# Cross-attention with layer normalisation, then a low-rank GELU feed-forward, both residual

A Trainium2 kernel in raw Bass, and a series of changes to it. Each change is traced through the code, then its result is given.

The kernel takes the 4,096 rows of x through 16 attention blocks of 256 rows and then 8 feed-forward blocks of 512 rows, with the attention result held in DRAM as `y_between`. Each engine runs its own program: PE transposes and multiplies, mostly in three passes over high and low float32r parts; ACT makes most of the high parts and evaluates exp and GELU; DVE normalises, clips, reduces and makes low parts; Pool does elementwise work; SP issues most DMAs. The blocks are software-pipelined: while block n is scored, PE transposes the probabilities of block n - 1, projects the queries of block n + 1, projects the output of block n - 2 and transposes the normalised rows of block n + 2. In the attention phase `ps_s` holds the scores, and the banks B4 to B7 are shared by most of the other products and transposes. Only counting semaphores order the engines, so every reuse of a bank or buffer needs a wait on a count that implies its previous readers have finished.

## The inputs

The reference program's inputs, by name, type and shape:

~~~text
x: float32 [2, 2048, 512]
ctx_768: float32 [2, 77, 384]
L0_xattn_Wq: float32 [512, 512]
L0_xattn_bq: float32 [512]
L0_xattn_Wk: float32 [384, 512]
L0_xattn_bk: float32 [512]
L0_xattn_Wv: float32 [384, 512]
L0_xattn_bv: float32 [512]
L0_xattn_Wo: float32 [512, 512]
L0_xattn_bo: float32 [512]
L0_ffn_U1: float32 [512, 128]
L0_ffn_V1: float32 [128, 2048]
L0_ffn_b1: float32 [2048]
L0_ffn_U2: float32 [2048, 128]
L0_ffn_V2: float32 [128, 512]
L0_ffn_b2: float32 [512]
~~~

## The kernel

This version passes the check below. Parts that the changes do not touch are left out, as marked.

~~~python
import concourse.bass as bass
from concourse import mybir
from contextlib import ExitStack
F32 = mybir.dt.float32
F32R = mybir.dt.float32r
ALU = mybir.AluOpType
ACT = mybir.ActivationFunctionType
AX = mybir.AxisListType
P = 128
B, S, D = 2, 2048, 512
KV, CKV = 77, 384
H = 16
DH = D // H
GH = P // DH
G = H // GH
GW = GH * KV
HKV = H * KV
NCH = -(-HKV // P)
KD = D // P
KC = CKV // P
R, FF = 128, 2048
NFF = FF // P
EPS = 1e-5
CLAMP = 10000.0
SCALE = DH ** -0.5
HALF = P // 2
TAIL = HALF // GH
TA = 256
NA = B * S // TA
TPB = S // P
TB = 512
UB = TB // P
NB = B * S // TB
def num(j, b, d=0):
    return 2 * j + (b + d)
def there(total, j, b, d):
    return not isinstance(j, int) or 0 <= 2 * j + b + d < total
def shift(j, b, d):
    return j + (b + d) // 2, (b + d) % 2
def is_block(n, j, b):
    return isinstance(j, int) and 2 * j + b == n
def until(eng, sem, value):
    if not isinstance(value, int) or value > 0:
        eng.wait_ge(sem, value)
def pairs(total, body):
    for j in range(total // 2 + 1):
        body(j)
def xattn_ffn(nc, x, ctx, wq, bq, wk, bk, wv, bv, wo, bo, u1, v1, b1, u2, v2, b2, out):
    x_t = x.rearrange("b (t p) d -> (b t) p d", p=P)
    y_dram = nc.dram_tensor("y_between", [B * S, D], F32).ap()
# ... lines 51 to 54 left out
    with stack:
        def sb(name, shape, dt=F32):
            return stack.enter_context(nc.sbuf_tensor(name, shape, dt))
        def sem(name):
            return stack.enter_context(nc.semaphore(name))
# ... lines 60 to 121 left out
        bank = [stack.enter_context(nc.psum_tensor(f"bank{i}", [P, 512], F32)) for i in range(4, 8)]
        ps_s = stack.enter_context(nc.psum_tensor("ps_s", [P, 4, 512], F32))
# ... lines 124 to 161 left out
        PASSES = ((0, 0), (0, 1), (1, 0))
        def tile_row(j, b, u):
            return 2 * j + (b * TPB + u)
        block = stack.enter_context(nc.Block())
        wq_half = lambda w, half: w[:, :, half * D // 2:(half + 1) * D // 2]
        TURNS, DOWNS = (4, 6, 8, 10), (5, 7, 9, 11)
        ADDS, STATS, NORMS = (1, 5, 9, 13), (5, 7, 9, 10), (12, 13, 14, 15)
        EARLY = 4
        def final(j, b, c):
            return is_block(NB - 1, j, b) and c == NFF - 1
        def early(j, b, c):
            return is_block(0, j, b) and c < EARLY
        @block.sync
        def _(sp):
            def held(value):
                return value if isinstance(value, int) else sp.snap(value)
            def load_x(j, b):
                jj, bb = j, b
                for u in range(2):
                    k = 2 * bb + u
                    row = held(tile_row(jj, bb, u))
                    until(sp, z_done, 2 * (2 * jj + bb - 2) + u + 1)
                    sp.dma_start(xa[:, k, :], x_t[row, :, :]).then_inc(in_x[k], 16)
# ... lines 185 to 194 left out
            load_x(1, 1)
            sp.wait_ge(v_copied, 2)
            sp.wait_ge(zeroed, 1)
            for r in range(2):
# ... lines 199 to 207 left out
            def load_ffn():
                sp.wait_ge(k_full, 1)
                sp.dma_start(v1_f, v1).then_inc(in_ffn, 16)
                sp.dma_start(u2_f, u2.rearrange("(k p) n -> p k n", p=P)).then_inc(in_ffn, 16)
                sp.dma_start(u1_f, u1.rearrange("(k p) n -> p k n", p=P)).then_inc(in_ffn, 16)
                sp.dma_start(v2_f, v2).then_inc(in_ffn, 16)
            def load_y(j, b):
                until(sp, outs[b], 16 * UB * (j - 1))
                if is_block(2, j, b):
                    sp.wait_ge(ffn_lo[3], 1)
                sp.dma_start(y_of(j, b), y_b[j + b * (S // TB), :, :, :]).then_inc(in_y[b], 16)
            def body(j):
                for b in range(2):
                    if is_block(0, j, b):
                        sp.wait_ge(wo_lo, 1)
                    if is_block(3, j, b):
                        load_ffn()
# ... lines 225 to 236 left out
                    if there(NA, j, b, -2):
                        for u in range(2):
                            k = 2 * b + u
                            row = held(tile_row(j - 1, b, u))
                            sp.wait_ge(y_done, 2 * num(j, b, -2) + u + 1)
                            sp.dma_start(y_t[row, :, :], xb[:, k, :]).then_inc(y_out[k], 16)
                    if there(NA, j, b, 0):
# ... lines 244 to 249 left out
            for k in range(4):
                sp.wait_ge(y_out[k], 16 * (NA // 2))
            def body2(j):
                for b in range(2):
                    if there(NB, j, b, 2):
                        load_y(j + 1, b)
                    if there(NB, j, b, -1):
                        jj, bb = shift(j, b, -1)
                        for t in range(UB):
                            row = UB * jj + (bb * TPB + t)
                            sp.wait_ge(o2_done, UB * num(j, b, -1) + t + 1)
                            sp.dma_start(out_t[row, :, :], y_of(jj, bb)[:, t, :])\
                              .then_inc(outs[bb], 16)
# ... lines 263 to 267 left out
        def _(pool):
# ... lines 269 to 290 left out
            pool.tensor_tensor(wo_r[:, 1, :, :], wo_f, wo_r[:, 0, :, :].bitcast(F32),
                               ALU.subtract).then_inc(wo_lo, 1)
            def heads(u):
                return sc[:, u, :].rearrange("p (h w) -> p h w", h=H)
            def subtract_max(j, b, u):
                k = 2 * b + u
                pool.wait_ge(s_max, 2 * num(j, b) + u + 1)
                pool.tensor_tensor(heads(u), heads(u),
                                   smax[:, k, :].unsqueeze(2).broadcast_to([P, H, KV]),
                                   ALU.subtract).then_inc(s_sub, 1)
# ... lines 301 to 311 left out
            def x_plus_bo(j, b, u):
                k = 2 * b + u
                if is_block(0, j, b) and u == 0:
                    pool.wait_ge(in_bo, 16)
                pool.wait_ge(in_xb[k], 16 * (j + 1))
                pool.tensor_tensor(xb[:, k, :], xb[:, k, :], bias_row[:, :], ALU.add).then_inc(xb_done, 1)
            def rstd2_of(j, b):
                n = 2 * j + b
                pool.wait_ge(mv2, UB * (n + 1))
                until(pool, z2_done, UB * n)
                pool.tensor_tensor(var_b[:, :, 0], mv_b[:, :, 1], eps_c[:, :], ALU.add).then_inc(var2, 1)
                pool.wait_ge(var2, n + 1)
                pool.tensor_tensor(rstd_b[:, :, 0], var_b[:, :, 0], mhalf[:, :], ALU.pow).then_inc(rstd2, 1)
# ... lines 325 to 347 left out
            def y_plus_b2(j, b, t):
                if is_block(0, j, b) and t == 0:
                    pool.wait_ge(in_b2, 16)
                pool.wait_ge(z2_done, UB * (2 * j + b) + t + 1)
                y = y_of(j, b)[:, t, :]
                pool.tensor_tensor(y, y, bias_row[:, :], ALU.add).then_inc(yb_done, 1)
            rstd2_of(0, 1)
            def body2(j):
                for b in range(2):
                    for c in range(NFF):
                        if c % 2 and there(NB, j, b, 0) and not final(j, b, c):
                            pool.wait_ge(h_hi_odd, 8 * num(j, b) + c // 2 + 1)
                            pool.tensor_tensor(hs[:, c % 4, 1, :], hg[:, c % 4, :],
                                               hs[:, c % 4, 0, :].bitcast(F32), ALU.subtract)\
                                .then_inc(h_lo_odd, 1)
                        if c == 11 and there(NB, j, b, 2):
                            rstd2_of(j + 1, b)
                        if c in ADDS and there(NB, j, b, 0):
                            y_plus_b2(j, b, ADDS.index(c))
# ... lines 367 to 369 left out
        def _(act):
            for row, v in ((0, bq), (G, bk), (2 * G, b1)):
                n = v.shape[0] // P
                act.dma_start(bias_f[row:row + n, :], v.rearrange("(g p) -> g p", p=P)).then_inc(in_bias, 16)
            act.dma_start(bias_row[:, :], bv.partition_broadcast(P)).then_inc(in_bv, 16)
            def turned_z(j, b):
                n = 2 * j + b
                for u in range(2):
                    bk_ = z_bank(j, b, u)
                    act.wait_ge(zt_full, 2 * n + u + 1)
                    act.activation(zt[:, 0, :, u * P:(u + 1) * P],
                                   bk_[:, :].rearrange("p (k t) -> p k t", k=KD), ACT.Copy).then_inc(zt_hi, 1)
            def q_copy(j, b, half):
                n = 2 * j + b
                act.wait_ge(q_full, 2 * n + half + 1)
                for i in range(2):
                    g = 2 * half + i
                    last = act.activation(qt[:, b, g, :], B4[:, i * TA:(i + 1) * TA], ACT.Identity,
                                          bias=bq_c[:, g:g + 1])
                last.then_inc(q_done, 1)
            for half in range(2):
                act.wait_ge(in_wq[half], 16)
                act.activation(wq_half(wq_r[:, 0, :, :], half), wq_half(wq_f, half), ACT.Copy).then_inc(wq_hi, 1)
                if half == 0:
                    turned_z(0, 0)
            act.wait_ge(bias_ready, 1)
            q_copy(0, 0, 0)
            act.wait_ge(in_wo, 16)
# ... lines 398 to 400 left out
            def copy_probs(j, b, u, parts):
                s = 2 * (2 * j + b) + u
                for part in parts:
                    c0, bk_ = 4 * part, (B5, B6, B5)[part]
                    nch = min(4, NCH - c0)
                    act.wait_ge(pt_full, 3 * s + (part + 1))
                    act.activation(pt[:, c0:c0 + nch, u * P:(u + 1) * P],
                                   bk_[:, 0:nch * P].rearrange("p (c t) -> p c t", c=nch),
                                   ACT.Copy).then_inc(pt_copied, 1)
            def exponent(j, b, u):
                act.wait_ge(s_sub, 2 * num(j, b) + u + 1)
                act.activation(sc[:, u, :], sc[:, u, :], ACT.Exp).then_inc(s_exp, 1)
            def heads_high(j, b):
                n = 2 * j + b
                act.wait_ge(pv_full, n + 1)
                for half, bk_ in ((0, B5), (1, B6)):
                    act.activation(ot[:, 0, half::2, :],
                                   bk_[:, :].rearrange("p (e t) -> p e t", e=2), ACT.Copy).then_inc(ot_hi, 1)
            def ffn_high(i):
                hi, src = ((u1_r[:, 0, :, :], u1_f), (v1_r[:, 0, :], v1_f), (v2_r[:, 0, :], v2_f),
                           (u2_r[:, 0, :, :], u2_f))[i]
                act.activation(hi, src, ACT.Copy).then_inc(ffn_hi[i], 1)
            def turned_z2(j, b, t):
                act.wait_ge(z2t_full, UB * (2 * j + b) + t + 1)
                act.activation(z2t[:, 0, :, t * P:(t + 1) * P],
                               z2_bank(j, b, t).rearrange("p (k t) -> p k t", k=KD),
                               ACT.Copy).then_inc(z2t_hi, 1)
            def p1_high(j, b):
                act.wait_ge(p1_full, 2 * j + b + 1)
                act.activation(p1t[:, b, 0, :], p1_bank(j, b)[:, :], ACT.Copy).then_inc(p1_hi, 1)
            def body(j):
                for b in range(2):
                    before, after = there(NA, j, b, -1), there(NA, j, b, 1)
                    for u in range(2):
                        if before:
                            copy_probs(*shift(j, b, -1), u, (0, 1))
                        if is_block(NA, j, b) and u == 0:
                            ffn_high(1)
                            p1_high(0, 0)
                        if after:
                            q_copy(*shift(j, b, 1), u)
                        if before:
                            copy_probs(*shift(j, b, -1), u, (2,))
                        if u == 0 and is_block(0, j, b):
                            act.wait_ge(v_copied, 2)
                            act.dma_start(bias_row[:, :], bo.partition_broadcast(P)).then_inc(in_bo, 16)
                        if u == 0 and there(NA, j, b, 0):
                            exponent(j, b, 0)
                    if there(NA, j, b, 2):
                        turned_z(j + 1, b)
                    if is_block(NA - 2, j, b):
                        act.wait_ge(q_full, 2 * NA)
                        act.wait_ge(in_ffn, 4 * 16)
# ... lines 454 to 466 left out
                    if before:
                        heads_high(*shift(j, b, -1))
                    if is_block(NA, j, b):
                        gelu(0, 0, 2)
# ... lines 471 to 474 left out
            def gelu(j, b, c):
# ... lines 476 to 479 left out
                if not isinstance(j, int) or n >= 4:
                    if c % 2:
                        act.wait_ge(h_lo_odd, 8 * num(j, b) + (c + 1) // 2 - 2)
                    else:
                        act.wait_ge(h_lo, 8 * num(j, b) + c // 2 - 1)
                act.activation(hg[:, c % 4, :], ps_s[:, c % 4, :], ACT.Gelu_apprx_tanh,
                               bias=b1_c[:, c:c + 1]).then_inc(h_gelu, 1)
            pairs(NA, body)
            def q2_high(j, b):
                act.wait_ge(u2_done, NFF * (2 * j + b + 1))
                act.activation(q2t[:, 0, :], (B4, B5)[b][:, :], ACT.Copy).then_inc(q2_hi, 1)
            def body2(j):
                for b in range(2):
                    for c in range(NFF):
                        if there(NB, j, b, 0):
                            n = NFF * num(j, b) + c
                            if not early(j, b, c):
                                gelu(j, b, c)
                            if c % 2:
                                if not isinstance(j, int) or n >= 4:
                                    act.wait_ge(u2_done, n - 3)
                                act.wait_ge(h_gelu, n + 1)
                                act.activation(hs[:, c % 4, 0, :], hg[:, c % 4, :], ACT.Copy)\
                                   .then_inc(h_hi_odd, 1)
                        if c == 3 and there(NB, j, b, -1):
                            q2_high(*shift(j, b, -1))
                        if c in TURNS and there(NB, j, b, 1):
                            turned_z2(*shift(j, b, 1), TURNS.index(c))
                        if c == 13 and there(NB, j, b, 1):
                            p1_high(*shift(j, b, 1))
            for j in range(NB // 2 + 1):
                body2(j)
        @block.vector
        def _(dve):
            def norm_stats(j, b, u):
                k = 2 * b + u
                n = 2 * (2 * j + b) + u
                dve.wait_ge(in_x[k], 16 * (j + 1))
                until(dve, z_done, n - 3)
                dve.bn_stats(stats[:, k, :], xa[:, k, :]).then_inc(stats_done, 1)
                dve.wait_ge(stats_done, n + 1)
                dve.memset(stall[:, :], 0.0)
                dve.bn_aggr(mv[:, k, :], stats[:, k, :]).then_inc(mv_done, 1)
            def norm_z(j, b):
                n = 2 * j + b
                dve.wait_ge(rstd_done, n + 1)
                for u in range(2):
                    k = 2 * b + u
                    until(dve, zt_full, 2 * n + u - 1)
                    dve.tensor_scalar(z[:, u, :], xa[:, k, :], mv[:, k, 0:1], rstd[:, k:k + 1],
                                      ALU.subtract, ALU.mult).then_inc(z_done, 1)
            def turned_z(j, b):
                n = 2 * j + b
                for u in range(2):
                    bk_ = z_bank(j, b, u)
                    dve.wait_ge(zt_hi, 2 * n + u + 1)
                    dve.tensor_tensor(zt[:, 1, :, u * P:(u + 1) * P],
                                      bk_[:, :].rearrange("p (k t) -> p k t", k=KD),
                                      zt[:, 0, :, u * P:(u + 1) * P].bitcast(F32),
                                      ALU.subtract).then_inc(zt_lo, 1)
            def v_sum(b):
                dve.wait_ge(v_full, b + 1)
                halves = lambda t: t[0:KV, :].rearrange("p (e r d) -> p r e d", e=2, r=2)
                dve.tensor_tensor(v_f[:, :, b, :, :], halves((B5, B7)[b]), halves(bias_row),
                                  ALU.add).then_inc(v_copied, 1)
            dve.wait_ge(ctx_turned, 1)
            dve.tensor_copy(once[:, 0:KC * B * KV], B7[:, 0:KC * B * KV]).then_inc(ctx_copied, 1)
            dve.wait_ge(bias_turned, 1)
            dve.tensor_copy(bias_c[:, :], B5[:, 0:2 * G + NFF]).then_inc(bias_ready, 1)
            norm_stats(0, 0, 0)
            norm_stats(0, 0, 1)
            norm_z(0, 0)
            dve.wait_ge(wq_hi, 1)
            dve.tensor_tensor(wq_half(wq_r[:, 1, :, :], 0), wq_half(wq_f, 0),
                              wq_half(wq_r[:, 0, :, :], 0).bitcast(F32), ALU.subtract).then_inc(wq_lo, 1)
            turned_z(0, 0)
            dve.wait_ge(k_full, 1)
            dve.wait_ge(bias_ready, 1)
            for g in range(G):
                src = ps_s[:, g // 3, (g % 3) * B * KV:(g % 3 + 1) * B * KV]
                last = dve.tensor_scalar(kt[:, g, :, :].rearrange("p b w -> p (b w)"), src,
                                         bk_c[:, g:g + 1], SCALE, ALU.add, ALU.mult)
            last.then_inc(k_copied, 1)
            norm_stats(0, 1, 0)
            norm_stats(0, 1, 1)
            norm_z(0, 1)
            dve.wait_ge(in_bv, 16)
            v_sum(0)
            v_sum(1)
            turned_z(0, 1)
            def clip(j, b, u):
                s = 2 * (2 * j + b) + u
                dve.wait_ge(s_full, s + 1)
                until(dve, s_norm, s - 1)
                dve.tensor_scalar(sc[:, u, :].rearrange("p (g w) -> p g w", g=G), ps_s[:, :, 0:GW],
                                  CLAMP, -CLAMP, ALU.min, ALU.max).then_inc(s_clip, 1)
            def heads(u):
                return sc[:, u, :].rearrange("p (h w) -> p h w", h=H)
            def maxima(j, b, u):
                k, s = 2 * b + u, 2 * (2 * j + b) + u
                dve.wait_ge(s_clip, s + 1)
                dve.tensor_reduce(smax[:, k, :], heads(u), AX.X, ALU.max).then_inc(s_max, 1)
            def sums(j, b, u):
                k, s = 2 * b + u, 2 * (2 * j + b) + u
                dve.wait_ge(s_exp, s + 1)
                dve.tensor_reduce(ssum[:, k, :], heads(u), AX.X, ALU.add).then_inc(s_sum, 1)
                dve.wait_ge(s_sum, s + 1)
                dve.reciprocal(rsum[:, k, :], ssum[:, k, :]).then_inc(s_rec, 1)
            def heads_low(j, b):
                n = 2 * j + b
                for half, bk_ in ((0, B5), (1, B6)):
                    dve.wait_ge(ot_hi, 2 * n + half + 1)
                    dve.tensor_tensor(ot[:, 1, half::2, :],
                                      bk_[:, :].rearrange("p (e t) -> p e t", e=2),
                                      ot[:, 0, half::2, :].bitcast(F32),
                                      ALU.subtract).then_inc(ot_lo, 1)
            def y_sum(j, b, u):
                k, s = 2 * b + u, 2 * (2 * j + b) + u
                dve.wait_ge(o_full, s + 1)
                dve.wait_ge(xb_done, s + 1)
                dve.tensor_tensor(xb[:, k, :], B7[:, :], xb[:, k, :], ALU.add).then_inc(y_done, 1)
            def ffn_low(i):
                dve.wait_ge(ffn_hi[i], 1)
                lo, src, hi = ((u1_r[:, 1, :, :], u1_f, u1_r[:, 0, :, :]), (v1_r[:, 1, :], v1_f, v1_r[:, 0, :]),
                               (v2_r[:, 1, :], v2_f, v2_r[:, 0, :]), (u2_r[:, 1, :, :], u2_f, u2_r[:, 0, :, :]))[i]
                dve.tensor_tensor(lo, src, hi.bitcast(F32), ALU.subtract).then_inc(ffn_lo[i], 1)
# ... lines 606 to 612 left out
            def norm_z2(j, b, t):
                n = 2 * j + b
                dve.wait_ge(rstd2, n + 1)
                until(dve, z2t_full, UB * (n - 1) + t + 1)
                dve.tensor_scalar(z2[:, t, :], y_of(j, b)[:, t, :], mv_b[:, t, 0:1], rstd_b[:, t, :],
                                  ALU.subtract, ALU.mult).then_inc(z2_done, 1)
            def turned_z2(j, b, t):
                dve.wait_ge(z2t_hi, UB * (2 * j + b) + t + 1)
                dve.tensor_tensor(z2t[:, 1, :, t * P:(t + 1) * P],
                                  z2_bank(j, b, t).rearrange("p (k t) -> p k t", k=KD),
                                  z2t[:, 0, :, t * P:(t + 1) * P].bitcast(F32),
                                  ALU.subtract).then_inc(z2t_lo, 1)
            def p1_low(j, b):
                dve.wait_ge(p1_hi, 2 * j + b + 1)
                dve.tensor_tensor(p1t[:, b, 1, :], p1_bank(j, b)[:, :], p1t[:, b, 0, :].bitcast(F32),
                                  ALU.subtract).then_inc(p1_lo, 1)
            def h_split(j, b, c):
                n = NFF * num(j, b) + c
                dve.wait_ge(h_gelu, n + 1)
                if not isinstance(j, int) or n >= 4:
                    dve.wait_ge(u2_done, n - 3)
                dve.tensor_copy(hs[:, c % 4, 0, :], hg[:, c % 4, :]).then_inc(h_hi, 1)
                dve.wait_ge(h_hi, 8 * num(j, b) + c // 2 + 1)
                dve.tensor_tensor(hs[:, c % 4, 1, :], hg[:, c % 4, :],
                                  hs[:, c % 4, 0, :].bitcast(F32), ALU.subtract).then_inc(h_lo, 1)
            def first_blocks():
                clip(0, 0, 0)
                maxima(0, 0, 0)
                norm_stats(1, 0, 0)
                norm_stats(1, 0, 1)
                clip(0, 0, 1)
                norm_z(1, 0)
                sums(0, 0, 0)
                maxima(0, 0, 1)
                turned_z(1, 0)
                clip(0, 1, 0)
                norm_stats(1, 1, 0)
                sums(0, 0, 1)
                maxima(0, 1, 0)
                norm_stats(1, 1, 1)
                clip(0, 1, 1)
                norm_z(1, 1)
                maxima(0, 1, 1)
                sums(0, 1, 0)
                turned_z(1, 1)
                norm_stats(2, 0, 0)
                norm_stats(2, 0, 1)
                sums(0, 1, 1)
                heads_low(0, 0)
            def body(j):
                if isinstance(j, int) and j == 0:
                    first_blocks()
                    return
                for b in range(2):
                    here, before = there(NA, j, b, 0), there(NA, j, b, -1)
                    for u in range(2):
# ... lines 669 to 685 left out
                            ffn_low(2)
                        if u == 0 and there(NA, j, b, -2):
                            y_sum(j - 1, b, 0)
                        if is_block(NA, j, b) and u == 0:
                            ffn_low(3)
                        if is_block(NA + 1, j, b) and u == 0:
                            h_split(0, 0, 2)
                        if is_block(NA - 2, j, b):
                            norm_stats2(0, 0, u)
                        if there(NA, j, b, 3):
                            norm_stats(*shift(j, b, 3), u)
                    if there(NA, j, b, 2):
                        turned_z(j + 1, b)
                    if there(NA, j, b, -2):
                        y_sum(j - 1, b, 1)
                    if is_block(NA - 1, j, b):
                        turned_z2(0, 0, 0)
                        turned_z2(0, 0, 1)
                    if here and not is_block(NA - 1, j, b):
                        sums(j, b, 1)
                    if is_block(NA, j, b):
                        norm_stats2(0, 1, 0)
                        norm_stats2(0, 1, 1)
                    if before:
                        heads_low(*shift(j, b, -1))
                    if is_block(NA - 1, j, b):
                        turned_z2(0, 0, 2)
                        turned_z2(0, 0, 3)
                        sums(j, b, 1)
                    if is_block(NA, j, b):
                        norm_stats2(0, 1, 2)
                        norm_stats2(0, 1, 3)
                        h_split(0, 0, 0)
            pairs(NA, body)
            def q2_low(j, b):
                dve.wait_ge(q2_hi, 2 * j + b + 1)
                dve.tensor_tensor(q2t[:, 1, :], (B4, B5)[b][:, :], q2t[:, 0, :].bitcast(F32),
                                  ALU.subtract).then_inc(q2_lo, 1)
            def out_sum(j, b, t):
                n = UB * (2 * j + b) + t
                dve.wait_ge(o2_full, n + 1)
                dve.wait_ge(yb_done, n + 1)
                y = y_of(j, b)[:, t, :]
                dve.tensor_tensor(y, o2_bank(j, b, t), y, ALU.add).then_inc(o2_done, 1)
            for t in range(UB):
                norm_z2(0, 1, t)
            def body2(j):
                for b in range(2):
                    for c in range(NFF):
                        if there(NB, j, b, 0):
                            if c % 2 == 0 and not early(j, b, c):
                                h_split(j, b, c)
                        if there(NB, j, b, 0) and final(j, b, c):
                            dve.wait_ge(h_hi_odd, 8 * NB)
                            dve.tensor_tensor(hs[:, c % 4, 1, :], hg[:, c % 4, :],
                                              hs[:, c % 4, 0, :].bitcast(F32), ALU.subtract)\
                               .then_inc(h_lo_last, 1)
                        if c == 3 and there(NB, j, b, -1):
                            q2_low(*shift(j, b, -1))
                        if c in TURNS and there(NB, j, b, 1):
                            turned_z2(*shift(j, b, 1), TURNS.index(c))
                        if c in DOWNS and there(NB, j, b, -1):
                            out_sum(*shift(j, b, -1), DOWNS.index(c))
                        if c in STATS and there(NB, j, b, 2):
                            norm_stats2(j + 1, b, STATS.index(c))
                        if c in NORMS and there(NB, j, b, 2):
                            norm_z2(j + 1, b, NORMS.index(c))
                        if c == 13 and there(NB, j, b, 1):
                            p1_low(*shift(j, b, 1))
            for j in range(NB // 2 + 1):
                body2(j)
        @block.tensor
        def _(pe):
            def product(ps, lhs, rhs, first=True, last=True):
                for i, (a, c) in enumerate(PASSES):
                    mm = pe.matmul(ps, lhs(a), rhs(c), start=first and i == 0,
                                   stop=last and i == len(PASSES) - 1)
                return mm
            def turn_z(j, b):
                n = 2 * j + b
                for u in range(2):
                    bk_ = z_bank(j, b, u)
                    pe.wait_ge(z_done, 2 * n + u + 1)
                    if u == 0:
                        if isinstance(j, int) and n < 3:
                            until(pe, zt_lo, 2 * n - 1)
                        else:
                            pe.wait_ge(pt_copied, 6 * n - 13)
                    elif is_block(2, j, b):
                        pe.wait_ge(v_copied, 2)
                    elif is_block(3, j, b):
                        pe.wait_ge(zt_lo, 2 * n)
                    else:
                        until(pe, q_done, 2 * n)
                    for k in range(KD):
                        last = pe.transpose(bk_[:, k * P:(k + 1) * P], z[:, u, k * P:(k + 1) * P],
                                            ident[:, :])
                    last.then_inc(zt_full, 1)
            def project_q(j, b, half):
                n = 2 * j + b
                pe.wait_ge(zt_lo, 2 * n + 2)
                if half:
                    pe.wait_ge(q_done, 2 * n + 1)
                elif is_block(2, j, b) or is_block(3, j, b):
                    pe.wait_ge(q_done, 2 * n)
                for i in range(2):
                    g = 2 * half + i
                    for k in range(KD):
                        last = product(B4[:, i * TA:(i + 1) * TA],
                                       lambda a: wq_r[:, a, k, g * P:(g + 1) * P],
                                       lambda a: zt[:, a, k, :], k == 0, k == KD - 1)
                last.then_inc(q_full, 1)
            def scores(j, b, u):
                n = 2 * j + b
                pe.wait_ge(q_done, 2 * n + 2)
                until(pe, s_clip, 2 * n + u)
                for g in range(G):
                    for i in range(GH):
                        rows = slice(i * DH, (i + 1) * DH)
                        last = pe.matmul(ps_s[:, i, g * KV:(g + 1) * KV], qt[rows, b, g, u * P:(u + 1) * P],
                                         kt[rows, g, b, :])
                last.then_inc(s_full, 1)
            def turn_probs(j, b, u, parts):
                n = 2 * j + b
                s = 2 * n + u
                for part in parts:
                    bk_ = (B5, B6, B5)[part]
                    if part == 0:
                        pe.wait_ge(s_norm, s + 1)
                        if u == 0 and isinstance(j, int) and n == 0:
                            pe.wait_ge(v_copied, 1)
                        elif u == 0:
                            pe.wait_ge(ot_lo, 2 * n - 1)
                        else:
                            pe.wait_ge(pt_copied, 3 * s)
                    elif part == 1 and u == 0:
                        if isinstance(j, int) and n == 0:
                            pe.wait_ge(zt_lo, 5)
                        else:
                            pe.wait_ge(ot_lo, 2 * n)
                    elif part == 2:
                        pe.wait_ge(pt_copied, 3 * s + 1)
                    for c in range(4 * part, min(4 * part + 4, NCH)):
                        last = pe.transpose(bk_[:, (c % 4) * P:(c % 4 + 1) * P],
                                            sn[:, u, c * P:(c + 1) * P], ident[:, :])
                    last.then_inc(pt_full, 1)
            def weigh_values(j, b):
                n = 2 * j + b
                pe.wait_ge(pt_copied, 6 * n + 6)
                if there(NA, j, b, 3):
                    pe.wait_ge(zt_lo, 2 * (n + 3) + 1)
                for e in range(2):
                    for part in range(2):
                        for i in range(GH):
                            c = 2 * GH + e if part else 2 * i + e
                            for r, bk_ in ((0, B5), (1, B6)):
                                rows = slice(r * HALF, (r + 1) * HALF)
# ... lines 843 to 845 left out
                last.then_inc(pv_full, 1)
            def project_out(j, b, u):
                n = 2 * j + b
                pe.wait_ge(ot_lo, 2 * n + 2)
                until(pe, y_done, 2 * n + u)
                for k in range(KD):
                    last = product(B7[:, :], lambda a: ot[:, a, k, u * P:(u + 1) * P],
                                   lambda a: wo_r[:, a, k, :], k == 0, k == KD - 1)
                last.then_inc(o_full, 1)
            def turn_z2(j, b, t):
                n = 2 * j + b
                pe.wait_ge(z2_done, UB * n + t + 1)
                if is_block(0, j, b):
                    until(pe, z2t_lo, t - 1)
                elif t == 0:
                    until(pe, p1_lo, n)
                else:
                    pe.wait_ge(z2t_lo, UB * n + t)
                for k in range(KD):
                    last = pe.transpose(z2_bank(j, b, t)[:, k * P:(k + 1) * P], z2[:, t, k * P:(k + 1) * P],
                                        ident[:, :])
                last.then_inc(z2t_full, 1)
            def project_u1(j, b):
                n = 2 * j + b
                pe.wait_ge(z2t_lo, UB * (n + 1))
                for k in range(KD):
                    last = product(p1_bank(j, b)[:, :], lambda a: u1_r[:, a, k, :], lambda a: z2t[:, a, k, :],
                                   k == 0, k == KD - 1)
                last.then_inc(p1_full, 1)
            def v_product(b):
                for k in range(KC):
                    last = pe.matmul((B5, B7)[b][0:KV, :], ctxt_f[:, k, b, :], wv_f[:, k, :],
                                     start=k == 0, stop=k == KC - 1)
                last.then_inc(v_full, 1)
            def keep_warm(n):
                for i in range(n):
                    pe.transpose(B6[:, 0:P], ident[:, :], ident[:, :])
# ... lines 883 to 889 left out
            last.then_inc(ctx_turned, 1)
            pe.wait_ge(in_bias, 3 * 16)
            pe.transpose(B5[:, 0:2 * G + NFF], bias_f[:, :], ident[0:2 * G + NFF, 0:2 * G + NFF])\
              .then_inc(bias_turned, 1)
# ... lines 894 to 913 left out
            def hidden(j, b, c):
                n = 2 * j + b
                if c == 0:
                    pe.wait_ge(p1_lo, n + 1)
                if not isinstance(j, int) or NFF * n + c >= 4:
                    pe.wait_ge(h_gelu, NFF * n + c - 3)
                product(ps_s[:, c % 4, :], lambda a: v1_r[:, a, c * P:(c + 1) * P],
                        lambda a: p1t[:, b, a, :]).then_inc(h_full, 1)
            def project_u2(j, b, c):
                n = 2 * j + b
                if final(j, b, c):
                    pe.wait_ge(h_lo_last, 1)
                elif c % 2:
                    pe.wait_ge(h_lo_odd, 8 * n + (c + 1) // 2)
                else:
                    pe.wait_ge(h_lo, 8 * n + c // 2 + 1)
                if c == 0:
                    until(pe, q2_lo, n - 1)
                product((B4, B5)[b][:, :], lambda a: u2_r[:, a, c, :], lambda a: hs[:, c % 4, a, :],
                        c == 0, c == NFF - 1).then_inc(u2_done, 1)
            def body(j):
                for b in range(2):
                    here, before, after = there(NA, j, b, 0), there(NA, j, b, -1), there(NA, j, b, 1)
                    for u in range(2):
                        if here:
                            scores(j, b, u)
                        if u == 0 and there(NA, j, b, -2):
                            if is_block(2, j, b):
                                pe.wait_ge(wo_lo, 1)
                                pe.wait_ge(zt_lo, 8)
                            project_out(j - 1, b, 0)
                        if before:
                            turn_probs(*shift(j, b, -1), u, (0, 1))
                        if is_block(NA, j, b) and u == 0:
                            pe.wait_ge(ffn_lo[0], 1)
                            project_u1(0, 0)
                        if is_block(NA, j, b) and u == 1:
                            hidden(0, 0, 1)
                        if after:
                            project_q(*shift(j, b, 1), u)
                        if before:
                            turn_probs(*shift(j, b, -1), u, (2,))
                        if is_block(NA, j, b) and u == 0:
                            pe.wait_ge(ffn_lo[1], 1)
                            hidden(0, 0, 0)
                        if is_block(NA + 1, j, b) and u == 0:
                            pe.wait_ge(ffn_lo[3], 1)
                            project_u2(0, 0, 0)
                    if there(NA, j, b, 2):
                        turn_z(j + 1, b)
                    if there(NA, j, b, -2):
                        project_out(j - 1, b, 1)
                    if is_block(NA - 1, j, b):
                        pe.wait_ge(s_clip, 2 * NA)
                        turn_z2(0, 0, 0)
                        turn_z2(0, 0, 1)
                    if before:
                        if is_block(1, j, b):
                            pe.wait_ge(v_placed, 16 * (2 + 2 * GH))
                        weigh_values(*shift(j, b, -1))
                    if is_block(NA - 1, j, b):
                        turn_z2(0, 0, 2)
                        turn_z2(0, 0, 3)
                    if is_block(NA, j, b):
                        hidden(0, 0, 2)
                        hidden(0, 0, 3)
            pairs(NA, body)
            def project_v2(j, b, t):
                n = 2 * j + b
                pe.wait_ge(q2_lo, n + 1)
                if is_block(0, j, b) and t == 0:
                    pe.wait_ge(ffn_lo[2], 1)
                    pe.wait_ge(y_done, 2 * NA)
                if not is_block(NB - 1, j, b) or t == 0:
                    until(pe, o2_done, UB * n + t)
                product(o2_bank(j, b, t), lambda a: q2t[:, a, t * P:(t + 1) * P],
                        lambda a: v2_r[:, a, :]).then_inc(o2_full, 1)
            def body2(j):
                for b in range(2):
                    for c in range(NFF):
                        if there(NB, j, b, 0) and not early(j, b, c):
                            hidden(j, b, c)
                        if c >= 3 and there(NB, j, b, 0) and not (is_block(0, j, b) and c == 3):
                            project_u2(j, b, c - 3)
                        if c < 3 and there(NB, j, b, -1):
                            project_u2(*shift(j, b, -1), NFF + c - 3)
                        if c in TURNS and there(NB, j, b, 1):
                            turn_z2(*shift(j, b, 1), TURNS.index(c))
                        if c in DOWNS and there(NB, j, b, -1):
                            project_v2(*shift(j, b, -1), DOWNS.index(c))
                        if c == 12 and there(NB, j, b, 1):
                            project_u1(*shift(j, b, 1))
            for j in range(NB // 2 + 1):
                body2(j)
_NAMES = ["x", "ctx_768", "L0_xattn_Wq", "L0_xattn_bq", "L0_xattn_Wk", "L0_xattn_bk", "L0_xattn_Wv",
          "L0_xattn_bv", "L0_xattn_Wo", "L0_xattn_bo", "L0_ffn_U1", "L0_ffn_V1", "L0_ffn_b1",
          "L0_ffn_U2", "L0_ffn_V2", "L0_ffn_b2"]
def kernel(**inputs):
    import numpy as np
    import concourse.bacc as bacc
    from concourse.bass_utils import run_bass_kernel_spmd
    nc = bacc.Bacc("TRN2", target_bir_lowering=False, num_devices=1)
    arrays, args = {}, []
    for name in _NAMES:
        a = np.ascontiguousarray(inputs[name])
        arrays[f"in_{name}"] = a
        args.append(nc.dram_tensor(f"in_{name}", a.shape, mybir.dt.from_np(a.dtype), kind="ExternalInput").ap())
    out = nc.dram_tensor("out", inputs["x"].shape, F32, kind="ExternalOutput").ap()
# ... lines 1022 to 1025 left out
~~~

## The check

Each version is built for the chip and then run in the instruction-level simulator with its race detector on. The run must end, and the outputs must be finite and agree with the reference within bounds. A version can fail by a data race (a PSUM bank conflict among them), a semaphore race, a deadlock, NaN or inf, wrong values, a read of memory that it has not written, or a refusal by the build. The simulator fills memory that was never written with NaN and refuses most reads of bytes that still belong to an earlier tile.

## Change 1, to the kernel above

~~~diff
--- before.py
+++ after.py
@@ -432,6 +432,8 @@
                 for b in range(2):
                     before, after = there(NA, j, b, -1), there(NA, j, b, 1)
                     for u in range(2):
+                        if u == 0 and after:
+                            q_copy(*shift(j, b, 1), 0)
                         if before:
                             copy_probs(*shift(j, b, -1), u, (0, 1))
                         if is_block(NA, j, b) and u == 0:
@@ -528,9 +530,9 @@
                     until(dve, zt_full, 2 * n + u - 1)
                     dve.tensor_scalar(z[:, u, :], xa[:, k, :], mv[:, k, 0:1], rstd[:, k:k + 1],
                                       ALU.subtract, ALU.mult).then_inc(z_done, 1)
-            def turned_z(j, b):
-                n = 2 * j + b
-                for u in range(2):
+            def turned_z(j, b, us=(0, 1)):
+                n = 2 * j + b
+                for u in us:
                     bk_ = z_bank(j, b, u)
                     dve.wait_ge(zt_hi, 2 * n + u + 1)
                     dve.tensor_tensor(zt[:, 1, :, u * P:(u + 1) * P],
@@ -695,9 +697,11 @@
                         if there(NA, j, b, 3):
                             norm_stats(*shift(j, b, 3), u)
                     if there(NA, j, b, 2):
-                        turned_z(j + 1, b)
+                        turned_z(j + 1, b, (0,))
                     if there(NA, j, b, -2):
                         y_sum(j - 1, b, 1)
+                    if there(NA, j, b, 2):
+                        turned_z(j + 1, b, (1,))
                     if is_block(NA - 1, j, b):
                         turned_z2(0, 0, 0)
                         turned_z2(0, 0, 1)
@@ -761,9 +765,9 @@
                     mm = pe.matmul(ps, lhs(a), rhs(c), start=first and i == 0,
                                    stop=last and i == len(PASSES) - 1)
                 return mm
-            def turn_z(j, b):
-                n = 2 * j + b
-                for u in range(2):
+            def turn_z(j, b, us=(0, 1)):
+                n = 2 * j + b
+                for u in us:
                     bk_ = z_bank(j, b, u)
                     pe.wait_ge(z_done, 2 * n + u + 1)
                     if u == 0:
@@ -937,11 +941,8 @@
                     for u in range(2):
                         if here:
                             scores(j, b, u)
-                        if u == 0 and there(NA, j, b, -2):
-                            if is_block(2, j, b):
-                                pe.wait_ge(wo_lo, 1)
-                                pe.wait_ge(zt_lo, 8)
-                            project_out(j - 1, b, 0)
+                        if u == 0 and after:
+                            project_q(*shift(j, b, 1), 0)
                         if before:
                             turn_probs(*shift(j, b, -1), u, (0, 1))
                         if is_block(NA, j, b) and u == 0:
@@ -949,8 +950,13 @@
                             project_u1(0, 0)
                         if is_block(NA, j, b) and u == 1:
                             hidden(0, 0, 1)
-                        if after:
-                            project_q(*shift(j, b, 1), u)
+                        if u == 0 and there(NA, j, b, -2):
+                            if is_block(2, j, b):
+                                pe.wait_ge(wo_lo, 1)
+                                pe.wait_ge(zt_lo, 8)
+                            project_out(j - 1, b, 0)
+                        if u == 1 and after:
+                            project_q(*shift(j, b, 1), 1)
                         if before:
                             turn_probs(*shift(j, b, -1), u, (2,))
                         if is_block(NA, j, b) and u == 0:
@@ -960,9 +966,11 @@
                             pe.wait_ge(ffn_lo[3], 1)
                             project_u2(0, 0, 0)
                     if there(NA, j, b, 2):
-                        turn_z(j + 1, b)
+                        turn_z(j + 1, b, (0,))
                     if there(NA, j, b, -2):
                         project_out(j - 1, b, 1)
+                    if there(NA, j, b, 2):
+                        turn_z(j + 1, b, (1,))
                     if is_block(NA - 1, j, b):
                         pe.wait_ge(s_clip, 2 * NA)
                         turn_z2(0, 0, 0)
~~~

The change moves half 0 of project_q ahead of turn_probs, adds an early q_copy for half 0 on the Scalar engine, delays project_out(j - 1, b, 0), and splits turn_z and the Vector engine's turned_z by u. Two things are to be checked: whether q_done rises exactly once for each half that project_q fills, and whether turn_z, project_out, turned_z and y_sum wait in orders free of a cycle.

On PE, `project_q(*shift(j, b, 1), 0)` stands once under `u == 0 and after`, and half 1 once under `u == 1 and after`, so `q_full` rises twice per block. On ACT the early `q_copy(*shift(j, b, 1), 0)` is new, while `q_copy(*shift(j, b, 1), u)` still stands under plain `if after:` and runs at u = 0 too. `q_done` therefore rises three times for each block from block 1 on.

In `body(0)` with b = 0 and u = 0, `before` is false, so both copies of block 1's half 0 are issued back to back. Each waits only on `q_full` at 3 and writes `qt[:, 1, 0, :]` and `qt[:, 1, 1, :]`. No wait on `q_done` separates the two writers of `qt`: a write-after-write race. `project_q(0, 1, 1)`, released at `q_done` 3, could also refill B4 under the second copy, but it stands behind `scores(0, 0, 1)`, so `qt` is met first.

The split orders agree: PE runs u = 0, `project_out`, u = 1, and DVE runs u = 0, `y_sum`, u = 1. No cycle forms there.

Verdict: it fails with a data race.

Result: the version failed with a data race.

~~~text
RaceCondition: Single-core race (core 0)
WRITE(qt) without proper synchronization with prior op WRITE(qt) which is Activation instruction #16, but this WRITE is only synchronized with Activation instructions through #15.
Prior Instruction I-954 : ACT Activation wait:S[q_full]>=3 out=[dt.float32@qt_set+1024:[[2048, 128], [1, 256]]] in=[dt.float32@bank4_set:[[512, 128], [1, 256]], dt.float32@bias_c_set:[[24, 128], [1, 1]], 1, 0] func=ActivationFunctionType.Identity 
Current Instruction I-957 : ACT Activation wait:S[q_full]>=3 out=[dt.float32@qt_set+1024:[[2048, 128], [1, 256]]] in=[dt.float32@bank4_set:[[512, 128], [1, 256]], dt.float32@bias_c_set:[[24, 128], [1, 1]], 1, 0] func=ActivationFunctionType.Identity 
~~~

## Change 2, to the kernel above

~~~diff
--- before.py
+++ after.py
@@ -819,10 +819,7 @@
                         else:
                             pe.wait_ge(pt_copied, 3 * s)
                     elif part == 1 and u == 0:
-                        if isinstance(j, int) and n == 0:
-                            pe.wait_ge(zt_lo, 5)
-                        else:
-                            pe.wait_ge(ot_lo, 2 * n)
+                        until(pe, ot_lo, 2 * n)
                     elif part == 2:
                         pe.wait_ge(pt_copied, 3 * s + 1)
                     for c in range(4 * part, min(4 * part + 4, NCH)):
~~~

The change replaces the wait before part 1 of turn_probs at u == 0, zt_lo at 5 for block 0 and ot_lo afterwards, with a single until on ot_lo at 2 * n. Two things are to be checked: whether block 0's part 1 writes B6 only after turned_z(1, 0) has read it, and whether every later block still waits for heads_low to finish with B6.

`turned_z(1, 0)` serves block 2. For u = 0, ACT reads the bank after `zt_full` at 5, and DVE reads it after `zt_hi` at 5 and raises `zt_lo` to 5, the count that the removed line awaited. For n = 0 the new wait has value 0, which `until` skips.

After the u = 0 transposes of `turn_z(1, 0)`, PE waits for `z_done` 6, `v_copied` 2, `q_done` 4, `s_clip` 2 and `s_norm` 1 before part 1. `norm_z(1, 0)`, `v_sum(1)` and `clip(0, 0, 1)` precede `turned_z(1, 0)` on DVE, and `q_copy(0, 1, 1)` precedes it on ACT. `s_norm` 1 is tile 0, whose `exponent` and `sums` also stand ahead of it. No count shows that ACT has read B6.

For n of 1 or more the value is positive, and `heads_low` of block n - 1 raises `ot_lo` to 2 * n with its B6 half, so later blocks hold. In block 0, PE may write B6 while ACT reads it, a bank collision by the Trainium skill's page "PSUM — Partial Sum Buffer".

Verdict: it fails with a data race.

Result: the version failed with a data race.

~~~text
PsumBankConflict: PSUM bank conflict (core 0): PE WRITE(bank6) and the earlier Activation READ(bank6) both use PSUM bank 2, partitions 0-31, and nothing orders them: the earlier instruction is Activation instruction #22 and engine PE is only synchronized with Activation instructions through #21. Two engines may not access one 2048-byte PSUM bank within the same 32-partition quadrant at the same time, reads included and whether or not their bytes overlap (here partitions 0-127 on Activation and 0-127 on PE): the bank is one single-ported RAM per partition and the hardware does not arbitrate. On trn2 the NEFF runs to completion and NRT reports TRAINIUM_NC_ERROR_TYPE_PSUM_COLLISION (NRT_EXEC_COMPLETED_WITH_ERR, code 1004), a colliding read can return corrupted data and a colliding Activation or DVE write is mostly dropped; measured for every pairing of a PE write, an Activation read or write and a DVE read or write in one block, clean across quadrants and across banks. Order the two with a semaphore wait, or put them on different banks. (neuron-cc's scheduler fences such pairs, in a pass concourse does not run; Tile serializes the accesses to each PSUM bank.)
[cut]
~~~

## Change 3, to the kernel above

~~~diff
--- before.py
+++ after.py
@@ -432,13 +432,15 @@
                 for b in range(2):
                     before, after = there(NA, j, b, -1), there(NA, j, b, 1)
                     for u in range(2):
+                        if u == 0 and after:
+                            q_copy(*shift(j, b, 1), 0)
                         if before:
                             copy_probs(*shift(j, b, -1), u, (0, 1))
                         if is_block(NA, j, b) and u == 0:
                             ffn_high(1)
                             p1_high(0, 0)
-                        if after:
-                            q_copy(*shift(j, b, 1), u)
+                        if u == 1 and after:
+                            q_copy(*shift(j, b, 1), 1)
                         if before:
                             copy_probs(*shift(j, b, -1), u, (2,))
                         if u == 0 and is_block(0, j, b):
@@ -528,9 +530,9 @@
                     until(dve, zt_full, 2 * n + u - 1)
                     dve.tensor_scalar(z[:, u, :], xa[:, k, :], mv[:, k, 0:1], rstd[:, k:k + 1],
                                       ALU.subtract, ALU.mult).then_inc(z_done, 1)
-            def turned_z(j, b):
-                n = 2 * j + b
-                for u in range(2):
+            def turned_z(j, b, us=(0, 1)):
+                n = 2 * j + b
+                for u in us:
                     bk_ = z_bank(j, b, u)
                     dve.wait_ge(zt_hi, 2 * n + u + 1)
                     dve.tensor_tensor(zt[:, 1, :, u * P:(u + 1) * P],
@@ -695,9 +697,11 @@
                         if there(NA, j, b, 3):
                             norm_stats(*shift(j, b, 3), u)
                     if there(NA, j, b, 2):
-                        turned_z(j + 1, b)
+                        turned_z(j + 1, b, (0,))
                     if there(NA, j, b, -2):
                         y_sum(j - 1, b, 1)
+                    if there(NA, j, b, 2):
+                        turned_z(j + 1, b, (1,))
                     if is_block(NA - 1, j, b):
                         turned_z2(0, 0, 0)
                         turned_z2(0, 0, 1)
@@ -761,9 +765,9 @@
                     mm = pe.matmul(ps, lhs(a), rhs(c), start=first and i == 0,
                                    stop=last and i == len(PASSES) - 1)
                 return mm
-            def turn_z(j, b):
-                n = 2 * j + b
-                for u in range(2):
+            def turn_z(j, b, us=(0, 1)):
+                n = 2 * j + b
+                for u in us:
                     bk_ = z_bank(j, b, u)
                     pe.wait_ge(z_done, 2 * n + u + 1)
                     if u == 0:
@@ -937,11 +941,8 @@
                     for u in range(2):
                         if here:
                             scores(j, b, u)
-                        if u == 0 and there(NA, j, b, -2):
-                            if is_block(2, j, b):
-                                pe.wait_ge(wo_lo, 1)
-                                pe.wait_ge(zt_lo, 8)
-                            project_out(j - 1, b, 0)
+                        if u == 0 and after:
+                            project_q(*shift(j, b, 1), 0)
                         if before:
                             turn_probs(*shift(j, b, -1), u, (0, 1))
                         if is_block(NA, j, b) and u == 0:
@@ -949,8 +950,13 @@
                             project_u1(0, 0)
                         if is_block(NA, j, b) and u == 1:
                             hidden(0, 0, 1)
-                        if after:
-                            project_q(*shift(j, b, 1), u)
+                        if u == 0 and there(NA, j, b, -2):
+                            if is_block(2, j, b):
+                                pe.wait_ge(wo_lo, 1)
+                                pe.wait_ge(zt_lo, 8)
+                            project_out(j - 1, b, 0)
+                        if u == 1 and after:
+                            project_q(*shift(j, b, 1), 1)
                         if before:
                             turn_probs(*shift(j, b, -1), u, (2,))
                         if is_block(NA, j, b) and u == 0:
~~~

The change runs project_q and q_copy for half 0 before the probability transposes and copies, puts project_out(j - 1, b, 0) after them, and splits only the Vector engine's turned_z around y_sum. Two things are to be checked: whether turn_z, project_out, turned_z and y_sum wait on each other without a cycle, and whether the earlier project_q writes B4 only after its previous readers finish.

Let n = 2j + b. PE issues `turn_z(j + 1, b)` for both u, then `project_out(j - 1, b, 1)`. No wait in `turn_z` is on `y_done` or on the `zt_lo` of its own block; its u = 1 wait, normally `q_done` at 2n + 4, is met by `q_copy` earlier in block n. DVE's `turned_z` at u = 0 therefore gets its transposes, and `y_sum(j - 1, b, 1)` gets `o_full`. `project_out` there also needs `y_sum(j - 1, b, 0)`, earlier on DVE. Among the waits now ahead of `project_out(j - 1, b, 0)` are `zt_lo` at 2n + 4, raised by `turned_z` in block n - 1, `s_norm` at 2n - 1, which rests on `sums` of block n - 1, and `ot_lo` at 2n - 3 and 2n - 2, raised by `heads_low` in block n - 1. No cycle forms.

`project_q` for block m = n + 1 waits for `zt_lo` at 2m + 2, so the transposed rows have been read. For m = 1 and m of 4 or more, `turn_z` at u = 1 has already waited for `q_done` at 2m; for 2 and 3 `project_q` waits itself. Half 1 waits for 2m + 1. ACT moves `q_copy` ahead of `copy_probs` likewise, so B4 is free at each fill.

Verdict: it passes the check.

Result: the version passed the check.

## Change 4, to the kernel above

~~~diff
--- before.py
+++ after.py
@@ -766,15 +766,10 @@
                 for u in range(2):
                     bk_ = z_bank(j, b, u)
                     pe.wait_ge(z_done, 2 * n + u + 1)
-                    if u == 0:
-                        if isinstance(j, int) and n < 3:
-                            until(pe, zt_lo, 2 * n - 1)
-                        else:
-                            pe.wait_ge(pt_copied, 6 * n - 13)
-                    elif is_block(2, j, b):
-                        pe.wait_ge(v_copied, 2)
-                    elif is_block(3, j, b):
-                        pe.wait_ge(zt_lo, 2 * n)
+                    if not (is_block(0, j, b) or is_block(1, j, b)):
+                        pe.wait_ge(s_clip, 2 * n - 2)
+                    elif u == 0:
+                        until(pe, zt_lo, 2 * n - 1)
                     else:
                         until(pe, q_done, 2 * n)
                     for k in range(KD):
@@ -786,8 +781,8 @@
                 pe.wait_ge(zt_lo, 2 * n + 2)
                 if half:
                     pe.wait_ge(q_done, 2 * n + 1)
-                elif is_block(2, j, b) or is_block(3, j, b):
-                    pe.wait_ge(q_done, 2 * n)
+                else:
+                    until(pe, q_done, 2 * n)
                 for i in range(2):
                     g = 2 * half + i
                     for k in range(KD):
@@ -799,6 +794,8 @@
                 n = 2 * j + b
                 pe.wait_ge(q_done, 2 * n + 2)
                 until(pe, s_clip, 2 * n + u)
+                if u == 0 and not is_block(0, j, b) and there(NA, j, b, 1):
+                    pe.wait_ge(zt_lo, 2 * n + 4)
                 for g in range(G):
                     for i in range(GH):
                         rows = slice(i * DH, (i + 1) * DH)
~~~

The change makes turn_z wait on s_clip from block 2 on, makes project_q wait on q_done for half 0 of every block after the first, and adds a zt_lo wait to scores. Two things are to be checked: whether s_clip at 2 * n - 2 covers every earlier reader of z_bank(j, b, u) for both u, and whether the zt_lo wait in scores can always be met.

For u = 0 and n = 3 the removed wait was `pt_copied` at 6 * 3 - 13 = 5. `copy_probs` raises that count for s = 1, part 1, read from B6, so it kept the transposes of `turn_z(1, 1)` off B6. The new wait is `s_clip` at 4, raised by `clip(0, 1, 1)`, which reads `ps_s`.

In `body(0)`, b = 1, u = 1, PE transposes part 1 of tile 1 into B6. `project_q(1, 0, 1)` then waits for `q_done` 5, from a `q_copy` that ACT issues before copying tile 1. Part 2 waits for `pt_copied` 4, which is part 0 only. `turn_z(1, 1)` follows with `z_done` 7 and `s_clip` 4, both from DVE. Nothing shows that ACT has finished part 1, so PE writes B6 against ACT's read. Losing `until(pe, q_done, 2 * n)` at u = 1 exposes B4 likewise, but only from block 4.

The `zt_lo` wait in `scores`, at 2 * n + 4, belongs to block n + 1. PE and DVE both issue that block's transposes and subtractions before `scores` of block n is needed, so it can be met.

Verdict: it fails with a data race.

Result: the version failed with a data race.

~~~text
PsumBankConflict: PSUM bank conflict (core 0): PE WRITE(bank6) and the earlier Activation READ(bank6) both use PSUM bank 2, partitions 0-31, and nothing orders them: the earlier instruction is Activation instruction #32 and engine PE is only synchronized with Activation instructions through #31. Two engines may not access one 2048-byte PSUM bank within the same 32-partition quadrant at the same time, reads included and whether or not their bytes overlap (here partitions 0-127 on Activation and 0-127 on PE): the bank is one single-ported RAM per partition and the hardware does not arbitrate. On trn2 the NEFF runs to completion and NRT reports TRAINIUM_NC_ERROR_TYPE_PSUM_COLLISION (NRT_EXEC_COMPLETED_WITH_ERR, code 1004), a colliding read can return corrupted data and a colliding Activation or DVE write is mostly dropped; measured for every pairing of a PE write, an Activation read or write and a DVE read or write in one block, clean across quadrants and across banks. Order the two with a semaphore wait, or put them on different banks. (neuron-cc's scheduler fences such pairs, in a pass concourse does not run; Tile serializes the accesses to each PSUM bank.)
[cut]
~~~

## Change 5, to the kernel above

~~~diff
--- before.py
+++ after.py
@@ -554,7 +554,7 @@
                               wq_half(wq_r[:, 0, :, :], 0).bitcast(F32), ALU.subtract).then_inc(wq_lo, 1)
             turned_z(0, 0)
             dve.wait_ge(k_full, 1)
-            dve.wait_ge(bias_ready, 1)
+            dve.wait_ge(in_bias, 16)
             for g in range(G):
                 src = ps_s[:, g // 3, (g % 3) * B * KV:(g % 3 + 1) * B * KV]
                 last = dve.tensor_scalar(kt[:, g, :, :].rearrange("p b w -> p (b w)"), src,
@@ -565,7 +565,6 @@
             norm_z(0, 1)
             dve.wait_ge(in_bv, 16)
             v_sum(0)
-            v_sum(1)
             turned_z(0, 1)
             def clip(j, b, u):
                 s = 2 * (2 * j + b) + u
@@ -638,6 +637,7 @@
             def first_blocks():
                 clip(0, 0, 0)
                 maxima(0, 0, 0)
+                v_sum(1)
                 norm_stats(1, 0, 0)
                 norm_stats(1, 0, 1)
                 clip(0, 0, 1)
~~~

The change replaces the Vector engine's bias_ready wait before the kt writes with a wait on in_bias, and moves v_sum(1) into first_blocks after maxima(0, 0, 0). Two things are to be checked: whether bias_c is complete and ordered before bk_c is read, and whether each reuse of B7 and bias_row still follows v_sum(1), with no v_copied wait closing a cycle.

DVE itself writes `bias_c`, in one `tensor_copy` of all 24 columns, after `bias_turned`; PE raises that only after `in_bias` reached 48. The wait for `in_bias` at 16 is therefore already met. Between that copy and the first read of `bk_c`, DVE issues both `norm_stats`, each of which waits on `stats_done` from a `bn_stats` behind the copy. The Trainium skill's page "VectorE: DVE Perf Modes" says one intervening operation already removes a stale scalar read. `bias_c` is complete and ordered.

`v_sum(1)` still raises `v_copied` to 2 after reading B7 and `bias_row`. `turn_z(1, 0)` at u = 1 waits for that 2 before B7 is reused, and ACT waits for it before the `bo` DMA into `bias_row`.

Ahead of `v_sum(1)` now stand `turned_z(0, 1)`, `clip(0, 0, 0)` and `maxima(0, 0, 0)`. `clip` needs `scores(0, 0, 0)`, first in PE's `body(0)`, with `q_done` at 2. ACT's `v_copied` wait follows those copies, SP's follows `load_x(1, 1)`, and PE's follows `scores(0, 0, 1)`. None feeds `v_sum(1)`, so no cycle closes.

Verdict: it passes the check.

Result: the version passed the check.

## Change 6, to the kernel above

~~~diff
--- before.py
+++ after.py
@@ -953,6 +953,11 @@
                             project_q(*shift(j, b, 1), u)
                         if before:
                             turn_probs(*shift(j, b, -1), u, (2,))
+                        if there(NA, j, b, -2):
+                            if isinstance(j, int) and num(j, b, -2) == 0 and u == 0:
+                                pe.wait_ge(wo_lo, 1)
+                                pe.wait_ge(zt_lo, 8)
+                            project_out(j - 1, b, u)
                         if is_block(NA, j, b) and u == 0:
                             pe.wait_ge(ffn_lo[1], 1)
                             hidden(0, 0, 0)
@@ -961,8 +966,6 @@
                             project_u2(0, 0, 0)
                     if there(NA, j, b, 2):
                         turn_z(j + 1, b)
-                    if there(NA, j, b, -2):
-                        project_out(j - 1, b, 1)
                     if is_block(NA - 1, j, b):
                         pe.wait_ge(s_clip, 2 * NA)
                         turn_z2(0, 0, 0)
@@ -1003,8 +1006,7 @@
                             project_v2(*shift(j, b, -1), DOWNS.index(c))
                         if c == 12 and there(NB, j, b, 1):
                             project_u1(*shift(j, b, 1))
-            for j in range(NB // 2 + 1):
-                body2(j)
+            pairs(NB, body2)
 _NAMES = ["x", "ctx_768", "L0_xattn_Wq", "L0_xattn_bq", "L0_xattn_Wk", "L0_xattn_bk", "L0_xattn_Wv",
           "L0_xattn_bv", "L0_xattn_Wo", "L0_xattn_bo", "L0_ffn_U1", "L0_ffn_V1", "L0_ffn_b1",
           "L0_ffn_U2", "L0_ffn_V2", "L0_ffn_b2"]
~~~

The change adds project_out(j - 1, b, u) after part 2 of turn_probs for both u, drops the call after turn_z, leaves the earlier u == 0 code, and runs the Tensor engine's body2 through pairs. Two things are to be checked: whether o_full rises exactly once for each y_sum, and whether B7 is never rewritten before y_sum has read it.

In block 2, `body(1)` with b = 0 and u = 0, the kept line `project_out(j - 1, b, 0)` fills B7 for block 0 and raises `o_full` to 1. After part 2 of `turn_probs`, the added call issues `project_out(0, 0, 0)` again. With u = 1 this makes three increments of `o_full` per block for two `y_sum` calls.

`y_sum(0, 0, 0)` on DVE is released at `o_full` 1 and reads B7. The repeated call waits for `ot_lo` at 2 and `until(pe, y_done, 2 * n + u)`, whose value is 0 and is skipped. Between the two calls PE waits for `s_norm` 3, `ot_lo`, `zt_lo` 8, `q_done` 6 and `pt_copied` 7. The two DVE counts come from `first_blocks`, ahead of any `y_sum`, and the others belong to block 1's probabilities and block 2's queries. PE may write B7 while DVE reads it, a PSUM collision.

The extra increment would also release `y_sum(0, 0, 1)` at `o_full` 2 too soon, but that needs the second call to have finished. `pairs(NB, body2)` expands to the same loop as before.

Verdict: it fails with a data race.

Result: the version failed with a data race.

~~~text
PsumBankConflict: PSUM bank conflict (core 0): PE WRITE(bank7) and the earlier DVE READ(bank7) both use PSUM bank 3, partitions 0-31, and nothing orders them: the earlier instruction is DVE instruction #78 and engine PE is only synchronized with DVE instructions through #73. Two engines may not access one 2048-byte PSUM bank within the same 32-partition quadrant at the same time, reads included and whether or not their bytes overlap (here partitions 0-127 on DVE and 0-127 on PE): the bank is one single-ported RAM per partition and the hardware does not arbitrate. On trn2 the NEFF runs to completion and NRT reports TRAINIUM_NC_ERROR_TYPE_PSUM_COLLISION (NRT_EXEC_COMPLETED_WITH_ERR, code 1004), a colliding read can return corrupted data and a colliding Activation or DVE write is mostly dropped; measured for every pairing of a PE write, an Activation read or write and a DVE read or write in one block, clean across quadrants and across banks. Order the two with a semaphore wait, or put them on different banks. (neuron-cc's scheduler fences such pairs, in a pass concourse does not run; Tile serializes the accesses to each PSUM bank.)
[cut]
~~~
